# Transformer pass: softmax and linear attention, composed feed-forward, low-rank linear layer

A Trainium2 kernel in raw Bass, and a series of changes to it. Each change is traced through the code, then its result is given.

The kernel runs two attention layers (softmax and linear), a feed-forward layer and a linear layer with a low-rank term, each with a modulated layer norm and a gated residual. `setup_phase` picks 32 table entries for each of two matrices, and `compose` builds those weight matrices from the entries: sync loads slots of a ring `raw`, scalar and vector split them into `hi` and `lo`, and the tensor engine accumulates the products in the eight `acc` banks. Most matrix products use such a split, run as three passes (`PASSES`). In each phase every engine that takes part has its own instruction stream, and counting semaphores order buffer fills, reads and reuse. The attention streams step through `body` by batch, and preparation for batch 0 falls in the step `b == -1` or just before it.

## The inputs

The reference program's inputs, by name, type and shape:

~~~text
L0_attn_x: float32 [16, 512, 256]
L0_attn_q_proj_weight: float32 [256, 256]
L0_attn_k_proj_weight: float32 [256, 256]
L0_attn_v_proj_weight: float32 [256, 256]
L0_attn_o_proj_weight: float32 [256, 256]
L0_ffn_fc1_A: float32 [64, 256, 64]
L0_ffn_fc1_B: float32 [64, 64, 1024]
L0_ffn_fc2_A: float32 [64, 1024, 64]
L0_ffn_fc2_B: float32 [64, 64, 256]
L0_ffn_fc1_logits: float32 [64]
L0_ffn_fc2_logits: float32 [64]
L0_c: float32 [16, 256]
L0_wmod: float32 [256, 1536]
L1_attn_w_attn: float32 [256, 768]
L1_attn_w_proj: float32 [256, 256]
L1_ffn_W: float32 [256, 256]
L1_ffn_b: float32 [256]
L1_ffn_lora_down: float32 [4, 100]
L1_ffn_lora_up: float32 [50, 4]
L1_ffn_down_aux: float32 [100, 256]
L1_ffn_up_aux: float32 [256, 50]
L1_c: float32 [16, 256]
L1_wmod: float32 [256, 1536]
~~~

## The kernel

This version passes the check below. Parts that the changes do not touch are left out, as marked.

~~~python
from contextlib import ExitStack
import numpy as np
import concourse.bass as bass
from concourse import mybir
ALU = mybir.AluOpType
ACT = mybir.ActivationFunctionType
F32 = mybir.dt.float32
F32R = mybir.dt.float32r
BF16 = mybir.dt.bfloat16
U32 = mybir.dt.uint32
AX_X = mybir.AxisListType.X
P = 128
D = 256
C = D // P
S = 512
T = S // P
HEADS = 16
HD = D // HEADS
F = 1024
FT = F // P
TOPK = 32
RANK = 64
SLOT = 64
ONES_ROW = 48
NEG = -1e30
LN_EPS = 1e-5
PASSES = ((0, 0), (1, 0), (0, 1))
# ... lines 28 to 31 left out
class Memory:
# ... lines 33 to 42 left out
    def sb(self, name, shape, dt=F32):
        return self.tensors.enter_context(self.nc.sbuf_tensor(f"{self.prefix}_{name}", shape, dt))
    def ps(self, name, shape=(P, 512), dt=F32):
        return self.tensors.enter_context(self.nc.psum_tensor(f"{self.prefix}_{name}", list(shape), dt))
    def sem(self, name):
        self.semaphores.append(self.nc.alloc_semaphore(name=f"{self.prefix}_{name}"))
# ... lines 49 to 59 left out
def valid(b, n):
    return not isinstance(b, int) or 0 <= b < n
class Stream:
# ... lines 63 to 69 left out
    def load_gates(self, e):
        e.dma_start(self.gate[:], self.gates.rearrange("(o b) d -> o b d", o=1).to_broadcast([P, self.n, D])).then_inc(
            self.s["gates_loaded"], 16)
    def load(self, e, b, par, half_b):
        since(e, self.s[f"x_loaded{par}"], 16 * half_b)
        e.dma_start(self.x[:, ds(b, 1)].rearrange("p o t d -> p (o t) d"),
                    self.x_in[ds(b, 1)].rearrange("o p t d -> p (o t) d")).then_inc(self.s[f"x_loaded{par}"], 16)
    def loaded(self, e, par, half_b):
        e.wait_ge(self.s[f"x_loaded{par}"], 16 * (half_b + 1))
    def multiply(self, e, b, part, bank):
        if part == 0:
            e.wait_ge(self.s["gates_loaded"], 16)
            since(e, self.s["x_done"], 2 * b)
        e.tensor_tensor(self.gated[:, 2 * part:2 * part + 2, :], bank[:].rearrange("p (t d) -> p t d", t=2),
                        self.gate[:, ds(b, 1), :].to_broadcast([P, 2, D]), ALU.mult).then_inc(self.s["gated_done"], 1)
    def add(self, e, b, part):
        e.wait_ge(self.s["gated_done"], 2 * b + part + 1)
        rows = slice(2 * part, 2 * part + 2)
        x = self.x[:, ds(b, 1), rows, :].rearrange("p o t d -> p (o t) d")
        e.tensor_tensor(x, x, self.gated[:, rows, :], ALU.add).then_inc(self.s["x_done"], 1)
    def store(self, e, b):
        e.wait_ge(self.s["x_done"], 2 * (b + 1))
        e.dma_start(self.x_out[ds(b, 1)].rearrange("o p t d -> p (o t) d"),
                    self.x[:, ds(b, 1)].rearrange("p o t d -> p (o t) d")).then_inc(self.s["stored"], 16)
class Norm:
    def __init__(self, m, x_in, consts, scale, shift, copies):
# ... lines 96 to 107 left out
        for name in ("x_loaded", "bn_done", "aggregating", "mv_done", "veps_done", "rstd_done", "nmr_done", "normed",
                     "hT_ready", "h32_done", "h_hi_done", "h_lo_done"):
            self.s[name] = m.sem(f"ln_{name}")
    def load(self, e, b):
        since(e, self.s["normed"], T * b)
        e.dma_start(self.x[:], self.x_in[b]).then_inc(self.s["x_loaded"], 16)
    def rows(self, b, t):
        return self.x[:, ds(b, 1), t, :].rearrange("p o d -> p (o d)") if self.stream else self.x[:, t, :]
    def statistics(self, e, b, t):
        if t == 0:
            if not self.stream:
                e.wait_ge(self.s["x_loaded"], 16 * (b + 1))
            since(e, self.s["mv_done"], T * b)
        e.bn_stats(self.stats[:, t, :], self.rows(b, t)).then_inc(self.s["bn_done"], 1)
    def variance(self, e, b):
        since(e, self.s["normed"], T * b)
# ... lines 124 to 128 left out
        e.tensor_scalar(self.veps[:], self.mv[:, :, 1], LN_EPS, None, ALU.add).then_inc(self.s["veps_done"], 1)
    def rsqrt(self, e, b):
        e.wait_ge(self.s["veps_done"], b + 1)
        e.tensor_tensor(self.rstd[:], self.veps[:], self.k["minus_half"][:], ALU.pow).then_inc(self.s["rstd_done"], 1)
    def shift_of_mean(self, e, b):
        e.wait_ge(self.s["rstd_done"], b + 1)
        e.scalar_tensor_tensor(self.nmr[:], self.mv[:, :, 0], -1.0, self.rstd[:], ALU.mult,
                               ALU.mult).then_inc(self.s["nmr_done"], 1)
    def all_statistics(self, e, b):
        for t in range(T):
            self.statistics(e, b, t)
        self.variance(e, b)
        self.shift_of_mean(e, b)
# ... lines 142 to 152 left out
    def modulate(self, e, b, c, bank):
        e.wait_ge(self.s["hT_ready"], C * b + c + 1)
        since(e, self.s["h_lo_done"], C * (b - 1) + c + 1)
        e.activation(self.h32[:, c, :], bank[:], ACT.Identity, scale=self.scale[:, c, ds(b, 1)],
                     bias=self.shift[:, c, ds(b, 1)]).then_inc(self.s["h32_done"], 1)
    def modulate_hi(self, e, b, c, bank, copy):
        e.activation(self.h[copy][0][:, c, :], bank[:], ACT.Identity, scale=self.scale[:, c, ds(b, 1)],
                     bias=self.shift[:, c, ds(b, 1)]).then_inc(self.s["h_hi_done"], 1)
    def lo(self, e, b, c, copy):
        hi, lo = self.h[copy]
# ... lines 163 to 173 left out
def attention_phase(nc, m, n, layer, x_in, x_out, w_in, gates, consts, mods):
# ... lines 175 to 179 left out
    QL, KH, QH, KL = range(4)
# ... lines 181 to 209 left out
    SHARED = [("hT", 0, 1, 0), ("hT", 1, 1, 1), ("nrm", 1, -1, 3), ("qk", 0, 1, 5), ("qk", 1, 1, 8), ("qk", 2, 1, 10),
              ("qk", 3, 1, 13), ("nrm", 2, -1, 15), ("v", 0, 1, 18), ("v", 1, 1, 20), ("nrm", 3, -1, 23),
              ("aT", 0, -1, 25), ("aT", 1, -1, 26), ("o", 0, -1, 30), ("nrm", 0, 0, 33), ("o", 1, -1, 35)]
    READ = {"nrm": ("on_done", 4), "hT": (None, C), "qk": ("qk_lo_done" if softmax else "feat_done", 4),
            "v": ("v_done", 2), "aT": ("aT_lo_done", C), "o": ("gated_done", 2)}
    ACT_STEPS = {"hT": (("hT", 1),), "v": (("v", 1),), "aT": (("aT", 1),),
                 "qk": (("qk_hi", 1),) if softmax else (("ex", 1), ("qk_hi", 2))}
    DVE_STEPS = {"hT": (("hT", 1),), "nrm": (("nrm", 1),), "aT": (("aT", 1),), "o": (("o", 1),),
                 "qk": (("qk_lo", 1),) if softmax else (("feat", 1), ("qk_lo", 2))}
    STATISTICS = (12, 14, 17, 19)
    OTHERS = len(SHARED)
    ONES_SET = 6 if softmax else 2
    SLOTS = 40
# ... lines 223 to 248 left out
    def pair_of(b, p):
        return (b, p - 2) if p >= 2 else (b - 1, p + 6)
    def group_of(b, p):
        return (b, p // 2 - 2) if p >= 4 else (b - 1, p // 2 + 2)
    def slot(tile, which, slot_, g, rows, a, z):
        return tile[SLOT * slot_:SLOT * slot_ + rows, which, g, a:z]
    def where(p):
# ... lines 256 to 259 left out
    with nc.Block() as block:
        @block.sync
        def _(e):
# ... lines 263 to 268 left out
            def body(b, par, half_b):
                if valid(b + 2, n):
                    norm.load(e, b + 2)
                for p in range(8):
# ... lines 273 to 283 left out
                    if p == 2 and valid(b - 1, n):
                        since(e, s["stored"], 16 * (b - 1))
                        e.dma_start(xres[:], x_in[b - 1]).then_inc(s["xres_loaded"], 16)
                        since(e, s["gated_done"], 2 * (b - 1))
                        e.dma_start(gate[:], gates[ds(b - 1, 1), :].to_broadcast([P, D])).then_inc(s["gate_loaded"], 16)
                    if 3 <= p < 7 and valid(b + 1, n):
                        if p == 3:
                            since(e, s["st_ready"], 40 * b)
                            if isinstance(b, int) and b == -1:
                                e.wait_ge(s["ones_set"], ONES_SET)
                            e.wait_ge(s["qk_lo_done"], 4 * (b + 2))
                        for hh in ((0, 2), (1, 3), (4, 6), (5, 7))[p - 3]:
# ... lines 296 to 298 left out
                            for r, qv, kv in ((0, QH, KH), (1, QH, KL), (2, QL, KH)):
                                rows = pack[1 - par][SLOT * sl + HD * r:SLOT * sl + HD * r + HD].bitcast(F32)
                                dst = rows.rearrange("p w (c g) s -> p w c g s", c=C)[:, :, :, gg, :]
                                if kv == qv + 1:
                                    e.dma_start(dst, src[:, qv:qv + 2]).then_inc(done, 16)
                                else:
                                    e.dma_start(dst[:, 0], src[:, qv]).then_inc(done, 16)
                                    e.dma_start(dst[:, 1], src[:, kv]).then_inc(done, 16)
            bodies(e, n, body)
            store(n - 1)
            e.wait_ge(s["stored"], 16 * n)
        @block.gpsimd
        def _(e):
            norm.rsqrt(e, 0)
            e.wait_ge(norm.s["rstd_done"], 1)
            for i in range(2):
                if softmax:
                    e.memset(pack[i][32:64, 1, :, :].bitcast(F32), 1.0).then_inc(s["ones_set"], 1)
                    e.memset(pack[i][96:128, 1, :, :].bitcast(F32), 1.0).then_inc(s["ones_set"], 1)
                    e.wait_ge(s["ones_set"], 3 * i + 2)
                e.memset(vaug[i][:, :, :, HD:32], 1.0).then_inc(s["ones_set"], 1)
                if softmax:
                    e.wait_ge(s["ones_set"], 3 * i + 3)
            def add(b, i):
                e.wait_ge(s["gated_done"], 2 * b + i + 1)
                half = xres[:, 2 * i:2 * i + 2, :]
                e.tensor_tensor(half, half, gated[:, 2 * i:2 * i + 2, :], ALU.add).then_inc(s["x_done"], 1)
            def body(b, par, half_b):
                for p in range(8):
                    if p == 5 and valid(b + 2, n):
                        norm.rsqrt(e, b + 2)
                    bp, q = pair_of(b, p)
                    if valid(bp, n):
                        rows = pT[q // 2 % 2][:, q % 2, :]
                        for i, part in enumerate((rows[:, 0:2048].rearrange("p (a x) -> p a x", a=4)[:, :, 0:P],
                                                  rows[:, 0:2048].rearrange("p (a x) -> p a x", a=2)[:, :, 640:640 + P],
                                                  rows[:, 2048:2560].rearrange("p (a x) -> p a x", a=2)[:, :, 0:P])):
                            if i != 1:
                                exps_done(e, bp, 5 * q + (3 if i == 0 else 4))
                                e.sem_inc(s["masking"], 1)
                            e.affine_select(out=part, in_=part, pattern=[[0, part.shape[1]], [1, P]],
                                            compare_op=ALU.is_ge, fill=0.0, base=0,
                                            channel_multiplier=-1).then_inc(s["masked"], 1)
                    if p == 1 and valid(b - 2, n):
                        add(b - 2, 1)
                    if p == 7 and valid(b - 1, n):
                        e.wait_ge(s["xres_loaded"], 16 * b)
                        add(b - 1, 0)
            bodies(e, n, body)
            add(n - 1, 1)
        @block.scalar
        def _(e):
            def exp_unit(bp, q, u):
                i, bank = (5 * q + u) % 2, st[(5 * q + u) % len(st)]
                if softmax or i == 0:
# ... lines 354 to 359 left out
                    else:
                        e.activation(dst, bank[:], ACT.Copy).then_inc(s["exp0_done"], 1)
            def body(b, par, half_b):
                if isinstance(b, int) and b == -1:
                    for t in range(T):
                        norm.normalise(e, 0, t)
                for p in range(8):
                    bp, q = pair_of(b, p)
                    for u in range(5):
# ... lines 369 to 377 left out
                        if p % 2 == 0 and u == 0:
                            bg, G = group_of(b, p)
                            bg, G = (bg, G - 1) if G else (bg - 1, 3)
                            if valid(bg, n):
                                e.wait_ge(s["pv_ready"], 4 * bg + G + 1)
                                since(e, s["nrm_ready"], 4 * bg + G - 1)
                                e.activation(oT[:, G % 2, :], pv[:], ACT.Copy).then_inc(s["pv_copied"], 1)
                        if 5 * p + u in (32, 33, 34, 35) and valid(b + 2, n):
                            norm.normalise(e, b + 2, 5 * p + u - 32)
                        for step, part, bb, bank in due(ACT_STEPS, b, 5 * p + u):
# ... lines 388 to 393 left out
                            if step == "qk_hi":
                                which, c = (QH, KH)[part // 2], part % 2
                                if part == 0:
                                    since(e, s[f"packed{par}_0"], 256 * (half_b + 1))
                                    since(e, s[f"packed{par}_1"], 256 * (half_b + 1))
                                e.wait_ge(s["qk_ready" if softmax else "feat_done"], 4 * bb + part + 1)
                                e.activation(split[:, which, c, :], bank[:] if softmax else feat[:],
                                             ACT.Copy).then_inc(s["qk_hi_done"], 1)
                            if step == "v":
                                e.wait_ge(s["v_ready"], 2 * bb + part + 1)
                                if part == 0:
                                    since(e, s["pv_ready"], 4 * (bb - 1))
                                e.activation(vaug[1 - par][:, 2 * part:2 * part + 2, :, 0:HD],
                                             bank[:].rearrange("p (t h d) -> p t h d", t=2, d=HD),
                                             ACT.Copy).then_inc(s["v_done"], 1)
                            if step == "aT":
                                e.wait_ge(s["aT_ready"], C * bb + part + 1)
                                since(e, s["o_ready"], 2 * bb)
                                e.activation(aT[0][:, part, :], bank[:], ACT.Copy).then_inc(s["aT_hi_done"], 1)
            bodies(e, n, body)
        @block.vector
        def _(e):
            norm.all_statistics(e, 0)
            e.wait_ge(s["w_loaded"], 64)
            for i in range(4):
                e.tensor_copy(wt[0][:, i], wstage(i)).then_inc(s["w_hi_done"], 1)
                e.wait_ge(s["w_hi_done"], i + 1)
                e.tensor_tensor(wt[1][:, i], wstage(i), wt[0][:, i].bitcast(F32), ALU.subtract).then_inc(s["w_split"], 1)
            def maxima(b, p, u):
                unit = 40 * b + 5 * p + u
                e.wait_ge(s["nat_ready"], unit + 1)
                if u == 0:
                    since(e, s["mT_ready"], 8 * b + p - 1)
                bank, cols = nat[(5 * p + u) % 2], mcol[:, p % 2, :]
                g = u // 2
# ... lines 429 to 433 left out
                                    ALU.max).then_inc(s["max_done"], 1)
                else:
                    e.tensor_reduce(cols[:, 1:8:4], bank[:].rearrange("p (g k) -> p g k", g=2), AX_X,
                                    ALU.max).then_inc(s["max_done"], 1)
            def copy_unit(bp, q, u):
                if (5 * q + u) % 2:
                    if q % 2 == 0 and u < 2:
                        since(e, s["pv_ready"], 4 * bp + q // 2 - 1)
                    e.wait_ge(s["st_ready"], 40 * bp + 5 * q + u + 1)
                    e.tensor_copy(pT[q // 2 % 2][:, q % 2, 512 * u:512 * u + 512],
                                  st[(5 * q + u) % len(st)][:]).then_inc(s["exp1_done"], 1)
            def body(b, par, half_b):
                for slot_ in range(SLOTS):
                    p, u = slot_ // 5, slot_ % 5
                    bp, q = pair_of(b, p)
                    if softmax and valid(b, n):
                        maxima(b, p, u)
                    if not softmax and valid(bp, n):
                        copy_unit(bp, q, u)
                    if valid(b + 2, n):
                        if slot_ in STATISTICS:
                            norm.statistics(e, b + 2, STATISTICS.index(slot_))
                        if slot_ == 22:
                            norm.variance(e, b + 2)
                        if slot_ == 28:
# ... lines 459 to 497 left out
                        if step == "o":
                            e.wait_ge(s["o_ready"], 2 * bb + part + 1)
                            if part == 0:
                                e.wait_ge(s["gate_loaded"], 16 * (bb + 1))
                                since(e, s["x_done"], 2 * bb)
                            e.tensor_tensor(gated[:, 2 * part:2 * part + 2, :],
                                            bank[:].rearrange("p (t d) -> p t d", t=2),
                                            gate[:].rearrange("p (o d) -> p o d", o=1).to_broadcast([P, 2, D]),
                                            ALU.mult).then_inc(s["gated_done"], 1)
            bodies(e, n, body)
        @block.tensor
        def _(e):
            def scores(b, p, u, par, half_b):
                g0, sl = where(p)
                if p in (0, 2) and u == 0:
                    e.wait_ge(s[f"packed{par}_{p // 2}"], 256 * (half_b + 1))
                since(e, s["max_done"], 40 * b + 5 * p + u - 1)
                bank = nat[(5 * p + u) % 2]
                parts = [[(g0, 3, 0)], [(g0, 2, 0), (g0, 0, 384)], [(g0 + 1, 3, 0)], [(g0 + 1, 2, 0), (g0 + 1, 0, 384)],
                         [(g0, 1, 0), (g0 + 1, 1, 256)]][u]
                for i, (g, t, at) in enumerate(parts):
                    keys = P * (t + 1)
                    e.matmul(bank[:, at:at + keys], slot(pack[par], 0, sl, g, 48, P * t, P * t + P),
                             slot(pack[par], 1, sl, g, 48, 0, keys), start=(i == 0), stop=False, skip_group_check=True)
                diagonal = [bank[:, 384:512], bank[:, 256:512], bank[:, 384:512], bank[:, 256:512],
                            bank[:].rearrange("p (a x) -> p a x", a=2)[:, :, P:2 * P]][u]
                mask = k["neg_mask"][:, 0:len(parts) * P]
                if u == 4:
                    mask = mask.rearrange("p (a x) -> p a x", a=2)
                e.matmul(diagonal, k["ident_bf"][:], mask, start=False, stop=True,
                         skip_group_check=True).then_inc(s["nat_ready"], 1)
            def scores_t(b, p, u, par, half_b):
# ... lines 530 to 559 left out
            def shared(what, part, bb, bank):
                if what == "nrm":
                    e.wait_ge(s["pv_copied"], 4 * bb + part + 1)
                    for t in range(T):
                        mm = e.transpose(bank[:, t * P:(t + 1) * P], oT[:, part % 2, t * P:(t + 1) * P], k["ident"][:])
                    mm.then_inc(s["nrm_ready"], 1)
                if what == "hT":
                    norm.transpose(e, bb, part, bank)
                if what == "qk":
                    which, c = part // 2, part % 2
                    if part == 0:
                        e.wait_ge(norm.s["h_lo_done"], C * (bb + 1))
                        if isinstance(bb, int) and bb == 0:
                            e.wait_ge(s["w_split"], 4)
                    first = True
                    for a, z in PASSES:
                        for kc in range(C):
                            mm = e.matmul(bank[:], wt[a][:, which, kc, c * P:(c + 1) * P], h[z][:, kc, :],
                                          start=first, stop=(a, z, kc) == (*PASSES[-1], C - 1))
                            first = False
                    mm.then_inc(s["qk_ready"], 1)
                if what == "v":
                    for t in (2 * part, 2 * part + 1):
                        first = True
                        for a, z in PASSES:
                            for kc in range(C):
                                mm = e.matmul(bank[:, t % 2 * D:(t % 2 + 1) * D], h[z][:, kc, t * P:(t + 1) * P],
                                              wt[a][:, 2, kc, :], start=first,
                                              stop=(a, z, kc) == (*PASSES[-1], C - 1))
                                first = False
                    mm.then_inc(s["v_ready"], 1)
                if what == "aT":
# ... lines 592 to 607 left out
            def body(b, par, half_b):
                if isinstance(b, int) and b == 0:
                    e.wait_ge(s["ones_set"], ONES_SET)
                for p in range(8):
                    bp, q = pair_of(b, p)
# ... lines 613 to 632 left out
def setup_phase(nc, m, n, c_in, wmod_in, logits_in, consts, mods, gates, picked):
    k = consts
    idx, wcol = picked
    ROUNDS = TOPK // 8
# ... lines 637 to 659 left out
    COLS = (0, 1, 3, 4)
    with nc.Block() as block:
        @block.sync
        def _(e):
            e.dma_start(logit[:], logits_in.rearrange("(o f) x -> o f x", o=1)).then_inc(s["logits_loaded"], 16)
            for i in range(2):
                e.dma_start(ct[i][:], c_in[i].rearrange("(c p) b -> p c b", p=P)).then_inc(s["loaded"], 16)
                e.dma_start(wm[i][:], wmod_in[i].rearrange("(c p) j -> p c j", p=P)).then_inc(s["loaded"], 16)
            e.wait_ge(s["guard"], 6)
            e.dma_start(gates.rearrange("(l g) b d -> b l g d", l=2),
                        guarded[:].rearrange("b l (g d) -> b l g d", g=2)).then_inc(s["gates_stored"], 16)
            e.wait_ge(s["gates_stored"], 16)
        @block.gpsimd
        def _(e):
            e.memset(k["ident"][:], 0.0).then_inc(s["blank"], 1)
            e.memset(k["ident_bf"][:], 0.0).then_inc(s["blank"], 1)
            e.memset(k["neg_mask"][:], 0.0).then_inc(s["blank"], 1)
            e.memset(k["minus_half"][:], -0.5).then_inc(s["blank"], 1)
            e.wait_ge(s["blank"], 4)
            for t in ("ident", "ident_bf"):
                e.affine_select(out=k[t][:], in_=k[t][:], compare_op=ALU.not_equal, fill=1.0, base=0,
                                pattern=[[-1, P]], channel_multiplier=1).then_inc(s["blank"], 1)
            mask = k["neg_mask"][:].rearrange("p (a x) -> p a x", a=2)
            e.affine_select(out=mask, in_=mask, compare_op=ALU.is_ge, fill=NEG, base=0,
                            pattern=[[0, 2], [-1, P]], channel_multiplier=1).then_inc(s["blank"], 1)
        @block.scalar
        def _(e):
            e.wait_ge(s["picked"], 6 * ROUNDS)
            for f in range(2):
                e.activation(ew[:, f, :], vals[:, f, :], ACT.Exp, bias=shift[:, f:f + 1],
                             accum_out=total[:, f:f + 1]).then_inc(s["pick_exp_done"], 1)
            e.wait_ge(s["loaded"], 64)
            for i in range(2):
                e.activation(ce[i][:], ct[i][:], ACT.Exp, scale=-1.0).then_inc(s["exp_done"], 1)
        @block.vector
        def _(e):
            e.memset(ones[:], 1.0).then_inc(s["ones_set"], 1)
            e.wait_ge(s["logits_loaded"], 16)
            e.tensor_copy(rest[:], logit[:]).then_inc(s["copied"], 1)
            e.wait_ge(s["copied"], 1)
            done = 0
            for r in range(ROUNDS):
# ... lines 702 to 706 left out
                for f in range(2):
                    e.max_index(idx[:, f, top], vals[:, f, top], rest[:, f, :]).then_inc(s["picked"], 1)
                done += 2
                e.wait_ge(s["picked"], done)
# ... lines 711 to 749 left out
        def _(e):
            e.wait_ge(s["ones_set"], 1)
            e.wait_ge(s["weights_done"], 3)
            e.matmul(pw[:, 0:2 * TOPK], ones[:], weight[:].rearrange("o f k -> o (f k)"), start=True,
                     stop=True).then_inc(s["spread_ready"], 1)
            for i in range(2):
                e.wait_ge(s["silu"], i + 1)
                for jj, j in enumerate(COLS):
                    for c in range(C):
                        for kc in range(C):
                            at = (jj * C + c) * n
                            mm = e.matmul(pm[i][:, at:at + n], wm[i][:, kc, j * D + c * P:j * D + (c + 1) * P],
                                          sc[i][:, kc, :], start=(kc == 0), stop=(kc == C - 1))
                mm.then_inc(s["mods_ready"], 1)
                for jj, j in enumerate((2, 5)):
                    for kc in range(C):
                        mm = e.matmul(pg[i][0:n, jj * D:(jj + 1) * D], sc[i][:, kc, :],
                                      wm[i][:, kc, j * D:(j + 1) * D], start=(kc == 0), stop=(kc == C - 1))
                mm.then_inc(s["gates_ready"], 1)
def compose(nc, m, w_ab, w1, w2, picked):
    RING = 8
    SLOTS = TOPK // 2
    ROUNDS = SLOTS // RING
    WIDTH = ((D, F), (F, D))
    idx, wcol = picked
    raw = m.sb("raw", [P, RING, D + F])
    hi = m.sb("hi", [P, RING, D + F], F32R)
    lo = m.sb("lo", [P, RING, D + F], F32R)
    acc = [[m.ps(f"acc{f}{i}") for i in range(4)] for f in range(2)]
    names = "a_hi_done b_hi_done waited split_done multiplied hi_done lo_done" + "".join(
        f" loaded{i}" for i in range(RING))
    s = {name: m.sem(name) for name in names.split()}
    out = (w1, w2)
    def part_of(part, f, i):
        if f == 0:
            return out[0][part][:, i // 2, (i % 2) * 512:(i % 2) * 512 + 512]
        return out[1][part][:, 2 * i:2 * i + 2, :].rearrange("p a d -> p (a d)")
    with nc.Block() as block:
        @block.sync
        def _(e):
            def load(f, round_, first):
                wa = WIDTH[f][0]
                _, chosen = nc.values_load_multi_w_load_instructions(
                    idx[0:1, f, ds(round_ * (2 * RING), 2 * RING)], [mybir.EngineType.SP], min_val=0, max_val=63)
                for r in range(RING):
                    if not first:
                        e.wait_ge(s["split_done"], 2 * (round_ * RING + (f * SLOTS + r - RING + 1)))
                    for half in range(2):
                        rows = slice(64 * half, 64 * half + 64)
                        which = chosen[2 * r + half]
                        e.dma_start(raw[rows, r, 0:wa],
                                    w_ab[f][0][ds(which, 1)].rearrange("o r x -> (o r) x")).then_inc(s[f"loaded{r}"], 16)
                        e.dma_start(raw[rows, r, wa:D + F],
                                    w_ab[f][1][ds(which, 1)].rearrange("o r x -> (o r) x")).then_inc(s[f"loaded{r}"], 16)
            for f in range(2):
                load(f, 0, f == 0)
                with e.Fori(1, ROUNDS) as i:
                    load(f, i, False)
        @block.scalar
        def _(e):
            def split_hi(f, slot, r, round_, first):
                wa = WIDTH[f][0]
                if not first:
                    e.wait_ge(s["multiplied"], slot + (f * SLOTS - RING + 1))
                e.wait_ge(s[f"loaded{r}"], 64 * (round_ + 1))
                e.sem_inc(s["waited"], 1)
                e.activation(hi[:, r, 0:wa], raw[:, r, 0:wa], ACT.Copy,
                             scale=wcol[:, f, ds(slot, 1)]).then_inc(s["a_hi_done"], 1)
                e.activation(hi[:, r, wa:D + F], raw[:, r, wa:D + F], ACT.Copy).then_inc(s["b_hi_done"], 1)
            def sums_hi(f):
                for i in range(4):
                    e.wait_ge(s["multiplied"], SLOTS * (f + 1))
                    e.activation(part_of(0, f, i), acc[f][i][:], ACT.Copy).then_inc(s["hi_done"], 1)
            for f in range(2):
                for r in range(RING):
                    split_hi(f, r, r, f * ROUNDS, f == 0)
                if f == 1:
                    sums_hi(0)
                with e.Fori(1, ROUNDS) as i:
                    for r in range(RING):
                        split_hi(f, i * RING + r, r, i + f * ROUNDS, False)
            sums_hi(1)
        @block.vector
        def _(e):
            def split_lo(f, slot, r):
                wa = WIDTH[f][0]
                e.wait_ge(s["a_hi_done"], slot + (f * SLOTS + 1))
                e.sem_inc(s["waited"], 1)
                e.scalar_tensor_tensor(lo[:, r, 0:wa], raw[:, r, 0:wa], wcol[:, f, ds(slot, 1)],
                                       hi[:, r, 0:wa].bitcast(F32), ALU.mult, ALU.subtract).then_inc(s["split_done"], 1)
                e.wait_ge(s["b_hi_done"], slot + (f * SLOTS + 1))
                e.tensor_tensor(lo[:, r, wa:D + F], raw[:, r, wa:D + F], hi[:, r, wa:D + F].bitcast(F32),
                                ALU.subtract).then_inc(s["split_done"], 1)
            def sums_lo(f):
                for i in range(4):
                    e.wait_ge(s["hi_done"], 4 * f + i + 1)
                    e.tensor_tensor(part_of(1, f, i), acc[f][i][:], part_of(0, f, i).bitcast(F32),
                                    ALU.subtract).then_inc(s["lo_done"], 1)
            for f in range(2):
                for r in range(RING):
                    split_lo(f, r, r)
                if f == 1:
                    sums_lo(0)
                with e.Fori(1, ROUNDS) as i:
                    for r in range(RING):
                        split_lo(f, i * RING + r, r)
            sums_lo(1)
        @block.tensor
        def _(e):
            def multiply(f, slot, r, first):
                wa = WIDTH[f][0]
                e.wait_ge(s["split_done"], 2 * (slot + (f * SLOTS + 1)))
                part = (hi, lo)
                for y, z in PASSES:
                    if f == 0:
                        for i in range(4):
                            c, half = i // 2, i % 2
                            mm = e.matmul(acc[0][i][:], part[y][:, r, c * P:(c + 1) * P],
                                          part[z][:, r, wa + half * 512:wa + half * 512 + 512],
                                          start=first and (y, z) == (0, 0), stop=False, skip_group_check=True)
                    else:
                        for ft in range(FT):
                            mm = e.matmul(acc[1][ft // 2][:, ft % 2 * D:(ft % 2 + 1) * D],
                                          part[y][:, r, ft * P:(ft + 1) * P], part[z][:, r, wa:wa + D],
                                          start=first and (y, z) == (0, 0) and ft % 2 == 0, stop=False,
                                          skip_group_check=True)
                mm.then_inc(s["multiplied"], 1)
            for f in range(2):
                for r in range(RING):
                    multiply(f, r, r, r == 0)
                with e.Fori(1, ROUNDS) as i:
                    for r in range(RING):
                        multiply(f, i * RING + r, r, False)
def ffn_phase(nc, m, n, x_in, x_out, w_ab, picked, gates, consts, mods):
# ... lines 884 to 889 left out
    RING = 4
# ... lines 891 to 897 left out
    with nc.Block() as block:
        @block.sync
        def _(e):
            res.load(e, 0, 0, 0)
            res.load_gates(e)
            def body(b, par, half_b):
                if valid(b + 2, n):
                    res.load(e, b + 2, par, half_b + 1)
                if valid(b - 1, n):
                    res.store(e, b - 1)
            bodies(e, n, body)
            e.wait_ge(res.s["stored"], 16 * n)
        @block.gpsimd
        def _(e):
            def body(b, par, half_b):
                if valid(b + 1, n):
                    norm.rsqrt(e, b + 1)
                if valid(b - 1, n):
                    res.add(e, b - 1, 0)
                    res.add(e, b - 1, 1)
            bodies(e, n, body)
        @block.scalar
        def _(e):
            def body(b, par, half_b):
                for j in range(FT):
                    if j == 2 and valid(b + 1, n):
                        for t in range(T):
                            norm.normalise(e, b + 1, t)
                    if valid(b, n):
                        e.wait_ge(s["up_ready"], FT * b + j + 1)
                        since(e, s["g_lo_done"], FT * b + j - 1)
                        e.activation(g32[:, j % 2, :], up[j % 2][:], ACT.Gelu_apprx_tanh).then_inc(s["gelu_done"], 1)
                    if j == 5 and valid(b + 1, n):
                        for c in range(C):
                            norm.modulate(e, b + 1, c, hT[c])
            bodies(e, n, body)
        @block.vector
        def _(e):
            def body(b, par, half_b):
                for j in range(FT):
                    if j == 0 and valid(b + 1, n):
                        res.loaded(e, 1 - par, half_b + par)
                        norm.all_statistics(e, b + 1)
                    if j == 2 and valid(b - 1, n):
                        for part in range(2):
                            e.wait_ge(s["down_ready"], FT * b)
                            res.multiply(e, b - 1, part, down[1 - par][part])
                    if valid(b, n):
                        e.wait_ge(s["gelu_done"], FT * b + j + 1)
                        since(e, s["down_ready"], FT * b + j - RING + 1)
                        e.tensor_copy(g[0][:, j % RING, :], g32[:, j % 2, :]).then_inc(s["g_hi_done"], 1)
                        e.wait_ge(s["g_hi_done"], FT * b + j + 1)
                        e.tensor_tensor(g[1][:, j % RING, :], g32[:, j % 2, :], g[0][:, j % RING, :].bitcast(F32),
                                        ALU.subtract).then_inc(s["g_lo_done"], 1)
                    if j == 5 and valid(b + 1, n):
                        since(e, s["up_ready"], FT * b)
                        for c in range(C):
                            norm.split(e, b + 1, c, 1 - par)
            bodies(e, n, body)
# ... lines 957 to 980 left out
            def body(b, par, half_b):
                for j in range(FT):
                    if valid(b, n):
                        up_tile(b, j, par)
                    if j < 2 and valid(b - 1, n):
                        down_tile(b - 1, FT - 2 + j, 1 - par)
                    if j >= 2 and valid(b, n):
                        down_tile(b, j - 2, par)
                    if j == 5 and valid(b + 1, n):
                        for c in range(C):
                            since(e, norm.s["h32_done"], C * (b + 1))
                            norm.transpose(e, b + 1, c, hT[c])
            bodies(e, n, body)
def linear_phase(nc, m, n, x_in, x_out, w_t, bias, low_rank, gates, consts, mods):
# ... lines 995 to 1015 left out
    with nc.Block() as block:
        @block.sync
        def _(e):
            res.load(e, 0, 0, 0)
            res.load(e, 1, 1, 0)
            for dst, src in ((base[:], w_t.rearrange("(c p) n -> p c n", p=P)), (ldt[:], lora_down_t), (da[:], down_aux),
                             (lut[:], lora_up_t), (uat[:], up_aux_t), (b32[:], bias)):
                e.dma_start(dst, src).then_inc(s["w_loaded"], 16)
            res.load_gates(e)
            def body(b, par, half_b):
                if valid(b + 3, n):
                    res.load(e, b + 3, 1 - par, half_b + 1 + par)
                if valid(b - 1, n):
                    res.store(e, b - 1)
            bodies(e, n, body, ahead=3)
            e.wait_ge(res.s["stored"], 16 * n)
        @block.gpsimd
        def _(e):
            norm.rsqrt(e, 0)
            def body(b, par, half_b):
                if valid(b + 2, n):
                    norm.rsqrt(e, b + 2)
                if valid(b - 1, n):
                    res.add(e, b - 1, 0)
            bodies(e, n, body)
        @block.scalar
        def _(e):
            def body(b, par, half_b):
                if valid(b + 1, n):
                    for t in range(T):
                        norm.normalise(e, b + 1, t)
                    since(e, s["out_ready"], 2 * b)
                    for c in range(C):
                        norm.modulate(e, b + 1, c, hT[c])
                        norm.modulate_hi(e, b + 1, c, hT[c], 1 - par)
            bodies(e, n, body)
        @block.vector
        def _(e):
            e.memset(ones[:].bitcast(F32), 1.0).then_inc(s["ones_set"], 1)
            res.loaded(e, 0, 0)
            norm.all_statistics(e, 0)
# ... lines 1057 to 1069 left out
            e.wait_ge(s["w_hi_done"], 1)
            e.tensor_tensor(w[1][:], whole[:], w[0][:].bitcast(F32), ALU.subtract).then_inc(s["w_split"], 1)
            def body(b, par, half_b):
                if valid(b - 1, n):
                    for part in range(2):
                        e.wait_ge(s["out_ready"], 2 * (b - 1) + part + 1)
                        res.multiply(e, b - 1, part, out[1 - par][part])
                if valid(b + 2, n):
                    res.loaded(e, par, half_b + 1)
                    for t in range(T):
                        norm.statistics(e, b + 2, t)
                    norm.variance(e, b + 2)
                if valid(b - 1, n):
                    res.add(e, b - 1, 1)
                if valid(b + 2, n):
                    norm.shift_of_mean(e, b + 2)
                if valid(b + 1, n):
                    for c in range(C):
                        norm.lo(e, b + 1, c, 1 - par)
            bodies(e, n, body)
        @block.tensor
        def _(e):
            e.wait_ge(s["w_loaded"], 96)
            e.matmul(out[0][0][0:rank, 0:D], ldt[:], da[:], start=True, stop=True).then_inc(s["t1_ready"], 1)
            e.wait_ge(s["t1_done"], 1)
            e.matmul(out[0][0][0:ud, 0:D], lut[:], t1[:], start=True, stop=True).then_inc(s["t2_ready"], 1)
            e.wait_ge(s["t2_done"], 1)
            for c in range(C):
                mm = e.matmul(out[0][1][:, c * D:(c + 1) * D], t2[:, c * P:(c + 1) * P], uat[:], start=True, stop=True)
            mm.then_inc(s["w_ready"], 1)
            e.wait_ge(s["w_split"], 1)
            e.wait_ge(s["bias_split"], 1)
            e.wait_ge(s["ones_set"], 1)
            def body(b, par, half_b):
                for part in range(2):
                    if valid(b, n):
                        if part == 0:
                            e.wait_ge(norm.s["h_lo_done"], C * (b + 1))
                            since(e, res.s["gated_done"], 2 * (b - 1))
                        for t in (2 * part, 2 * part + 1):
                            dst = out[par][part][:, t % 2 * D:(t % 2 + 1) * D]
                            e.matmul(dst, ones[:], bias_parts[0][:], start=True, stop=False)
                            e.matmul(dst, ones[:], bias_parts[1][:], start=False, stop=False)
                            for a, z in PASSES:
                                for kc in range(C):
                                    mm = e.matmul(dst, norm.h[par][z][:, kc, t * P:(t + 1) * P], w[a][:, kc, :],
                                                  start=False, stop=(a, z, kc) == (*PASSES[-1], C - 1))
                        mm.then_inc(s["out_ready"], 1)
                    if part == 0 and valid(b + 1, n):
                        for c in range(C):
                            since(e, norm.s["h_hi_done"], C * b + c + 1)
                            since(e, norm.s["h32_done"], C * b + c + 1)
                            norm.transpose(e, b + 1, c, hT[c])
            bodies(e, n, body)
def program(nc, a, out):
    n = a["x"].shape[0]
    shape = [n, P, T, D]
    mid = [nc.dram_tensor(f"x_after{i}", shape, F32, kind="Internal").ap() for i in range(3)]
    gates = nc.dram_tensor("gates", [4, n, D], F32, kind="Internal").ap()
    with Memory(nc, "top") as top:
# ... lines 1130 to 1132 left out
        picked = (top.sb("idx", [1, 2, TOPK], U32), top.sb("wcol", [P, 2, TOPK // 2]))
        def pair(layer, which):
            return mods[layer][:, 2 * which + 1], mods[layer][:, 2 * which]
        with Memory(nc, "set") as m:
# ... lines 1137 to 1147 left out
def kernel(**inputs):
# ... lines 1149 to 1166 left out
    aps = {name: nc.dram_tensor(f"in_{name}", x.shape, mybir.dt.from_np(x.dtype), kind="ExternalInput").ap()
           for name, x in arrays.items()}
    out = nc.dram_tensor("out", arrays["x"].shape, F32, kind="ExternalOutput").ap()
# ... lines 1170 to 1174 left out
~~~

## The check

Each version is built for the chip and then run in the instruction-level simulator with its race detector on. The run must end, and the outputs must be finite and agree with the reference within bounds. A version can fail by a data race (a PSUM bank conflict among them), a semaphore race, a deadlock, NaN or inf, wrong values, a read of memory that it has not written, or a refusal by the build. The simulator fills memory that was never written with NaN and refuses most reads of bytes that still belong to an earlier tile.

## Change 1, to the kernel above

~~~diff
--- before.py
+++ after.py
@@ -767,7 +767,7 @@
                                       wm[i][:, kc, j * D:(j + 1) * D], start=(kc == 0), stop=(kc == C - 1))
                 mm.then_inc(s["gates_ready"], 1)
 def compose(nc, m, w_ab, w1, w2, picked):
-    RING = 8
+    RING = 4
     SLOTS = TOPK // 2
     ROUNDS = SLOTS // RING
     WIDTH = ((D, F), (F, D))
@@ -787,24 +787,23 @@
     with nc.Block() as block:
         @block.sync
         def _(e):
-            def load(f, round_, first):
+            def load(f, slot, r, first):
                 wa = WIDTH[f][0]
-                _, chosen = nc.values_load_multi_w_load_instructions(
-                    idx[0:1, f, ds(round_ * (2 * RING), 2 * RING)], [mybir.EngineType.SP], min_val=0, max_val=63)
+                if not first:
+                    e.wait_ge(s["split_done"], 2 * (slot + (f * SLOTS - RING + 1)))
+                for half in range(2):
+                    rows = slice(64 * half, 64 * half + 64)
+                    which = e.value_load(idx[0:1, f, ds(slot * 2 + half, 1)], min_val=0, max_val=63)
+                    e.dma_start(raw[rows, r, 0:wa],
+                                w_ab[f][0][ds(which, 1)].rearrange("o r x -> (o r) x")).then_inc(s[f"loaded{r}"], 16)
+                    e.dma_start(raw[rows, r, wa:D + F],
+                                w_ab[f][1][ds(which, 1)].rearrange("o r x -> (o r) x")).then_inc(s[f"loaded{r}"], 16)
+            for f in range(2):
                 for r in range(RING):
-                    if not first:
-                        e.wait_ge(s["split_done"], 2 * (round_ * RING + (f * SLOTS + r - RING + 1)))
-                    for half in range(2):
-                        rows = slice(64 * half, 64 * half + 64)
-                        which = chosen[2 * r + half]
-                        e.dma_start(raw[rows, r, 0:wa],
-                                    w_ab[f][0][ds(which, 1)].rearrange("o r x -> (o r) x")).then_inc(s[f"loaded{r}"], 16)
-                        e.dma_start(raw[rows, r, wa:D + F],
-                                    w_ab[f][1][ds(which, 1)].rearrange("o r x -> (o r) x")).then_inc(s[f"loaded{r}"], 16)
-            for f in range(2):
-                load(f, 0, f == 0)
+                    load(f, r, r, f == 0)
                 with e.Fori(1, ROUNDS) as i:
-                    load(f, i, False)
+                    for r in range(RING):
+                        load(f, i * RING + r, r, False)
         @block.scalar
         def _(e):
             def split_hi(f, slot, r, round_, first):
@@ -823,12 +822,14 @@
             for f in range(2):
                 for r in range(RING):
                     split_hi(f, r, r, f * ROUNDS, f == 0)
-                if f == 1:
-                    sums_hi(0)
                 with e.Fori(1, ROUNDS) as i:
                     for r in range(RING):
                         split_hi(f, i * RING + r, r, i + f * ROUNDS, False)
-            sums_hi(1)
+                if f == 1:
+                    for g in range(2):
+                        for i in range(4):
+                            e.wait_ge(s["multiplied"], SLOTS * (g + 1))
+                            e.activation(part_of(0, g, i), acc[g][i][:], ACT.Copy).then_inc(s["hi_done"], 1)
         @block.vector
         def _(e):
             def split_lo(f, slot, r):
@@ -840,20 +841,15 @@
                 e.wait_ge(s["b_hi_done"], slot + (f * SLOTS + 1))
                 e.tensor_tensor(lo[:, r, wa:D + F], raw[:, r, wa:D + F], hi[:, r, wa:D + F].bitcast(F32),
                                 ALU.subtract).then_inc(s["split_done"], 1)
-            def sums_lo(f):
+            for f in range(2):
+                with e.Fori(0, ROUNDS) as i:
+                    for r in range(RING):
+                        split_lo(f, i * RING + r, r)
+            for f in range(2):
                 for i in range(4):
                     e.wait_ge(s["hi_done"], 4 * f + i + 1)
                     e.tensor_tensor(part_of(1, f, i), acc[f][i][:], part_of(0, f, i).bitcast(F32),
                                     ALU.subtract).then_inc(s["lo_done"], 1)
-            for f in range(2):
-                for r in range(RING):
-                    split_lo(f, r, r)
-                if f == 1:
-                    sums_lo(0)
-                with e.Fori(1, ROUNDS) as i:
-                    for r in range(RING):
-                        split_lo(f, i * RING + r, r)
-            sums_lo(1)
         @block.tensor
         def _(e):
             def multiply(f, slot, r, first):
~~~

In `compose` the change shortens the ring to four slots, reads each table index by its own `value_load`, and puts the `acc` copies and subtractions after all slots of both matrices. Two things are to be checked: whether the `split_done`, `multiplied` and `loaded{r}` waits protect every reuse of `raw`, `hi` and `lo`, and whether each `hi_done` wait orders the subtraction after the copy that it reads.

With `RING = 4`, `SLOTS` is 16 and `ROUNDS` is 4; let G = 16 * f + slot run from 0 to 31. A slot's four DMAs raise `loaded{r}` by 64 once per round, and `split_hi` waits for `64 * (round_ + 1)` over rounds 0 to 7. `load` waits for `split_done` 2 * (G - 3), both splits of slots 0 to G - 4. Those splits waited for `a_hi_done` and `b_hi_done`, so every reader of the old `raw` slot has ended. `split_hi` waits for `multiplied` G - 3 before it overwrites `hi`, and `split_lo` writes `lo` only after that slot's `a_hi_done`; the matmuls on slot G - 4 are over for both.

The scalar engine makes eight copies after slot 31, each with one `hi_done`. Copy (g, i) gives increment 4g + i + 1, exactly the count awaited for (f, i). The Trainium skill's PSUM page states that this queue is strict FIFO and that an increment attached to an engine instruction fires on its completion. The vector engine awaits no `hi_done` before all 32 slots are split, so no circle forms.

Verdict: it passes the check.

Result: the version passed the check.

## Change 2, on top of change 1

This one passes the check and is taken as given; a later change starts from it.

~~~diff
--- before.py
+++ after.py
@@ -815,10 +815,6 @@
                 e.activation(hi[:, r, 0:wa], raw[:, r, 0:wa], ACT.Copy,
                              scale=wcol[:, f, ds(slot, 1)]).then_inc(s["a_hi_done"], 1)
                 e.activation(hi[:, r, wa:D + F], raw[:, r, wa:D + F], ACT.Copy).then_inc(s["b_hi_done"], 1)
-            def sums_hi(f):
-                for i in range(4):
-                    e.wait_ge(s["multiplied"], SLOTS * (f + 1))
-                    e.activation(part_of(0, f, i), acc[f][i][:], ACT.Copy).then_inc(s["hi_done"], 1)
             for f in range(2):
                 for r in range(RING):
                     split_hi(f, r, r, f * ROUNDS, f == 0)
~~~

## Change 3, on top of change 2

~~~diff
--- before.py
+++ after.py
@@ -309,21 +309,19 @@
             e.wait_ge(s["stored"], 16 * n)
         @block.gpsimd
         def _(e):
-            norm.rsqrt(e, 0)
-            e.wait_ge(norm.s["rstd_done"], 1)
             for i in range(2):
-                if softmax:
-                    e.memset(pack[i][32:64, 1, :, :].bitcast(F32), 1.0).then_inc(s["ones_set"], 1)
-                    e.memset(pack[i][96:128, 1, :, :].bitcast(F32), 1.0).then_inc(s["ones_set"], 1)
-                    e.wait_ge(s["ones_set"], 3 * i + 2)
+                e.memset(pack[i][32:64, 1, :, :].bitcast(F32), 1.0).then_inc(s["ones_set"], 1)
+                e.memset(pack[i][96:128, 1, :, :].bitcast(F32), 1.0).then_inc(s["ones_set"], 1)
+                e.wait_ge(s["ones_set"], 3 * i + 2)
                 e.memset(vaug[i][:, :, :, HD:32], 1.0).then_inc(s["ones_set"], 1)
-                if softmax:
-                    e.wait_ge(s["ones_set"], 3 * i + 3)
+                e.wait_ge(s["ones_set"], 3 * i + 3)
             def add(b, i):
                 e.wait_ge(s["gated_done"], 2 * b + i + 1)
                 half = xres[:, 2 * i:2 * i + 2, :]
                 e.tensor_tensor(half, half, gated[:, 2 * i:2 * i + 2, :], ALU.add).then_inc(s["x_done"], 1)
             def body(b, par, half_b):
+                if isinstance(b, int) and b == -1:
+                    norm.rsqrt(e, 0)
                 for p in range(8):
                     if p == 5 and valid(b + 2, n):
                         norm.rsqrt(e, b + 2)
@@ -413,7 +411,6 @@
             bodies(e, n, body)
         @block.vector
         def _(e):
-            norm.all_statistics(e, 0)
             e.wait_ge(s["w_loaded"], 64)
             for i in range(4):
                 e.tensor_copy(wt[0][:, i], wstage(i)).then_inc(s["w_hi_done"], 1)
@@ -443,6 +440,8 @@
                     e.tensor_copy(pT[q // 2 % 2][:, q % 2, 512 * u:512 * u + 512],
                                   st[(5 * q + u) % len(st)][:]).then_inc(s["exp1_done"], 1)
             def body(b, par, half_b):
+                if isinstance(b, int) and b == -1:
+                    norm.all_statistics(e, 0)
                 for slot_ in range(SLOTS):
                     p, u = slot_ // 5, slot_ % 5
                     bp, q = pair_of(b, p)
~~~

In `attention_phase` the change runs the `pack` memsets and their waits for both kinds of layer, and moves batch 0's `rsqrt` and `all_statistics` into the `b == -1` body. Two things are to be checked: whether the `ONES_SET` waits cover every memset of `pack` and `vaug` in both kinds of layer, and whether batch 0's statistics chain completes in the new order of each engine's stream.

Pool now makes six `ones_set` increments in either kind of layer: two for `pack` and one for `vaug`, for each i. `ONES_SET` is 6 for softmax but 2 otherwise, so in the linear kind the direct waits cover only `pack[0]`. Another path covers the rest. Pool waits for `3 * i + 3`, which is 6, before `body`, so `norm.rsqrt(e, 0)` raises `rstd_done` behind all six memsets. `shift_of_mean` on vector waits for that count ahead of the slot loop, where `DVE_STEPS` places `hT` and `qk_lo`. Sync's packing waits for `qk_lo_done` 4, and the tensor's `qk` for `h_lo_done` 2, both therefore later.

Vector does the four weight splits, waiting on `w_loaded` and `w_hi_done`, then four `bn_stats` behind `x_loaded` 16 and the variance, giving `veps_done` 1. Pool's memsets wait only on `ones_set`; its `rsqrt` then takes `veps_done` 1 and gives `rstd_done` 1, and vector gives `nmr_done`. Scalar normalises batch 0 in its own `b == -1` body. Sync's load of batch 1 waits for `normed` 4, so `x` stays intact through the chain.

Verdict: it passes the check.

Result: the version passed the check.

## Change 4, on top of change 1

~~~diff
--- before.py
+++ after.py
@@ -767,7 +767,7 @@
                                       wm[i][:, kc, j * D:(j + 1) * D], start=(kc == 0), stop=(kc == C - 1))
                 mm.then_inc(s["gates_ready"], 1)
 def compose(nc, m, w_ab, w1, w2, picked):
-    RING = 4
+    RING = 8
     SLOTS = TOPK // 2
     ROUNDS = SLOTS // RING
     WIDTH = ((D, F), (F, D))
@@ -822,6 +822,8 @@
             for f in range(2):
                 for r in range(RING):
                     split_hi(f, r, r, f * ROUNDS, f == 0)
+                if f == 1:
+                    sums_hi(0)
                 with e.Fori(1, ROUNDS) as i:
                     for r in range(RING):
                         split_hi(f, i * RING + r, r, i + f * ROUNDS, False)
~~~

In `compose` the change sets the ring to eight slots and adds a call of `sums_hi(0)` after the scalar engine's first ring of the second matrix. Two things are to be checked: whether each `hi_done` value that the vector engine awaits implies that the matching `part_of(0, f, i)` is written, and whether no scalar write of `part_of(0, 0, i)` is unordered with the vector engine's read.

`sums_hi(0)` makes four copies, `hi_done` 1 to 4. The loop over `g` and `i` still follows and makes eight more: g = 0 gives 5 to 8, g = 1 gives 9 to 12. For f = 1 the vector engine awaits 5 to 8, so it can read `part_of(0, 1, i)` unwritten. For f = 0 it awaits 1 to 4, and nothing keeps the second scalar write of `part_of(0, 0, i)` away from its read.

Before either, the scalar stream collides with itself. It writes `part_of(0, 0, 0)` right after the copies of slot 23 (16 * f + slot) and again after slot 31. In between, its largest `multiplied` wait is 15 + 16 - 8 + 1 = 24, which stands behind `b_hi_done` 24, the copy just ahead of `sums_hi(0)`. The loads it awaits go up to `split_done` 48, the same point, and the repeated copy's wait for 16 adds nothing. So the second write issues with the first not known complete: a data race. It comes first because `hi_done` 5 is that second write's own increment, and vector must still finish slot 31. Both writes carry equal values, so this pair alone changes no result; the miscount can.

Verdict: it fails with a data race.

Result: the version failed with a data race.

~~~text
RaceCondition: Single-core race (core 0)
WRITE(ffn_w1_hi) without proper synchronization with prior op WRITE(ffn_w1_hi) which is Activation instruction #1109, but this WRITE is only synchronized with Activation instructions through #1108.
Prior Instruction I-8744 : ACT Activation wait:S[comp_multiplied]>=16 out=[dt.float32r@ffn_w1_hi_set:[[2048, 128], [1, 512]]] in=[dt.float32@comp_acc00_set:[[512, 128], [1, 512]], 0, 1, 0] func=ActivationFunctionType.Copy  update:S[comp_hi_done]++1
Current Instruction I-8799 : ACT Activation wait:S[comp_multiplied]>=16 out=[dt.float32r@ffn_w1_hi_set:[[2048, 128], [1, 512]]] in=[dt.float32@comp_acc00_set:[[512, 128], [1, 512]], 0, 1, 0] func=ActivationFunctionType.Copy  update:S[comp_hi_done]++1
~~~

## Change 5, on top of change 1

~~~diff
--- before.py
+++ after.py
@@ -767,7 +767,7 @@
                                       wm[i][:, kc, j * D:(j + 1) * D], start=(kc == 0), stop=(kc == C - 1))
                 mm.then_inc(s["gates_ready"], 1)
 def compose(nc, m, w_ab, w1, w2, picked):
-    RING = 4
+    RING = 8
     SLOTS = TOPK // 2
     ROUNDS = SLOTS // RING
     WIDTH = ((D, F), (F, D))
@@ -822,14 +822,12 @@
             for f in range(2):
                 for r in range(RING):
                     split_hi(f, r, r, f * ROUNDS, f == 0)
+                if f == 1:
+                    sums_hi(0)
                 with e.Fori(1, ROUNDS) as i:
                     for r in range(RING):
                         split_hi(f, i * RING + r, r, i + f * ROUNDS, False)
-                if f == 1:
-                    for g in range(2):
-                        for i in range(4):
-                            e.wait_ge(s["multiplied"], SLOTS * (g + 1))
-                            e.activation(part_of(0, g, i), acc[g][i][:], ACT.Copy).then_inc(s["hi_done"], 1)
+            sums_hi(1)
         @block.vector
         def _(e):
             def split_lo(f, slot, r):
@@ -841,15 +839,20 @@
                 e.wait_ge(s["b_hi_done"], slot + (f * SLOTS + 1))
                 e.tensor_tensor(lo[:, r, wa:D + F], raw[:, r, wa:D + F], hi[:, r, wa:D + F].bitcast(F32),
                                 ALU.subtract).then_inc(s["split_done"], 1)
-            for f in range(2):
-                with e.Fori(0, ROUNDS) as i:
-                    for r in range(RING):
-                        split_lo(f, i * RING + r, r)
-            for f in range(2):
+            def sums_lo(f):
                 for i in range(4):
                     e.wait_ge(s["hi_done"], 4 * f + i + 1)
                     e.tensor_tensor(part_of(1, f, i), acc[f][i][:], part_of(0, f, i).bitcast(F32),
                                     ALU.subtract).then_inc(s["lo_done"], 1)
+            for f in range(2):
+                for r in range(RING):
+                    split_lo(f, r, r)
+                if f == 1:
+                    sums_lo(0)
+                with e.Fori(1, ROUNDS) as i:
+                    for r in range(RING):
+                        split_lo(f, i * RING + r, r)
+            sums_lo(1)
         @block.tensor
         def _(e):
             def multiply(f, slot, r, first):
~~~

In `compose` the change sets the ring to eight slots and moves the first matrix's `acc` copies and subtractions to just after the second matrix's first ring, keeping the per-slot `value_load`. Two things are to be checked: whether the scalar, vector and tensor streams can all advance past `sums_hi(0)` and `sums_lo(0)`, and whether the `split_done` wait in `load` protects each `raw` slot at this ring length.

With `RING = 8` and G = 16 * f + slot, scalar splits G = 0 to 23, runs `sums_hi(0)`, then splits 24 to 31. Vector has the same shape: `split_lo` for 0 to 23, `sums_lo(0)`, then 24 to 31. `sums_hi(0)` waits for `multiplied` 16, which needs `split_done` 32 from slots 0 to 15; vector gives these before it awaits any `hi_done`. The four copies give `hi_done` 1 to 4, which `sums_lo(0)` takes. Scalar's slots 24 to 31 wait for `multiplied` 17 to 24, and those multiplies need only splits that precede `sums_lo(0)`. `sums_hi(1)` waits for 32 and gives 5 to 8. From slot 16 on, the tensor engine writes only `acc[1]`, so `acc[0]` stays whole and no stream closes a circle.

`load` waits for 2 * (G - 7), the splits of slots 0 to G - 8, and G - 8 is the slot that last held `raw[:, r]`. Each of those splits waited for `a_hi_done` or `b_hi_done` of its slot, so the scalar reads have ended too. For slot 31 the wait is 48, all reached before `sums_lo(0)` can hold vector.

Verdict: it passes the check.

Result: the version passed the check.

## Change 6, to the kernel above

~~~diff
--- before.py
+++ after.py
@@ -443,6 +443,8 @@
                     e.tensor_copy(pT[q // 2 % 2][:, q % 2, 512 * u:512 * u + 512],
                                   st[(5 * q + u) % len(st)][:]).then_inc(s["exp1_done"], 1)
             def body(b, par, half_b):
+                if isinstance(b, int) and b == -1:
+                    norm.all_statistics(e, 0)
                 for slot_ in range(SLOTS):
                     p, u = slot_ // 5, slot_ % 5
                     bp, q = pair_of(b, p)
@@ -507,6 +509,8 @@
             bodies(e, n, body)
         @block.tensor
         def _(e):
+            e.wait_ge(s["w_split"], 4)
+            e.wait_ge(s["ones_set"], 6)
             def scores(b, p, u, par, half_b):
                 g0, sl = where(p)
                 if p in (0, 2) and u == 0:
@@ -569,8 +573,6 @@
                     which, c = part // 2, part % 2
                     if part == 0:
                         e.wait_ge(norm.s["h_lo_done"], C * (bb + 1))
-                        if isinstance(bb, int) and bb == 0:
-                            e.wait_ge(s["w_split"], 4)
                     first = True
                     for a, z in PASSES:
                         for kc in range(C):
~~~

In `attention_phase` the change adds an `all_statistics(e, 0)` call to the vector body at `b == -1`, and starts the tensor stream with waits for `w_split` and for six `ones_set` increments. Two things are to be checked: whether the counts of `bn_done`, `mv_done`, `veps_done` and `nmr_done` match what their waiters expect, and whether `ones_set` reaches six in both kinds of layer.

The call ahead of the vector's `body` remains, so batch 0 goes through `all_statistics` twice. Each run adds four to `bn_done` and one each to `veps_done` and `nmr_done`; `veps_done` reaches 2, the count that `rsqrt(e, 1)` takes as batch 1's variance. `ones_set` reaches 6 in a softmax layer. In the linear kind only the two `vaug` memsets run, so the tensor's wait for 6 is never met there.

What breaks first is the buffer that the second run reads. `norm.load` refills the one `x`. After the first run, scalar normalises batch 0 in its `b == -1` body, `normed` reaches 4, and sync's `norm.load(e, b + 2)` starts writing batch 1 into `x`, raising `x_loaded` to 32. Vector meanwhile passes its weight splits and reaches `bn_stats` at t = 0, whose wait is `16 * (b + 1)`, that is 16, met since batch 0's load. No wait puts this read before or after the DMA write: a data race. No step of it needs a tensor instruction, so it arises in either kind of layer before the unmet `ones_set` wait can bring the machine to rest.

Verdict: it fails with a data race.

Result: the version failed with a data race.

~~~text
RaceCondition: Single-core race (core 0)
READ(soft_ln_x) without proper synchronization with prior op WRITE(soft_ln_x) that updates soft_ln_x_loaded to 32, but this READ only waited on soft_ln_x_loaded >= 16 since its last clear or decrement (64 increments before that are not counted). The prior op is SDMA packets on HWDGE queue of SP (qSPDynamicHW) engines 0,1,2,3,4,5,6,7,8,9,10,11,12,13,14,15 (#11 on engine 0).
Prior Instruction I-265 :  SP DMACopy wait:S[soft_ln_normed]>=4 out=[dt.float32@soft_ln_x_set:[[1024, 128], [1, 1024]]] in=[dt.float32@in_x_set+131072:[[1024, 128], [1, 1024]]] queue=qSPDynamicHW mode=Copy oob_is_err=True cce_op=AluOpType.bypass single_packet=False ant_dge_precooked=True  update:S[soft_ln_x_loaded]+=16
[cut]
~~~

## Change 7, to the kernel above

~~~diff
--- before.py
+++ after.py
@@ -767,7 +767,7 @@
                                       wm[i][:, kc, j * D:(j + 1) * D], start=(kc == 0), stop=(kc == C - 1))
                 mm.then_inc(s["gates_ready"], 1)
 def compose(nc, m, w_ab, w1, w2, picked):
-    RING = 8
+    RING = 4
     SLOTS = TOPK // 2
     ROUNDS = SLOTS // RING
     WIDTH = ((D, F), (F, D))
@@ -816,19 +816,17 @@
                 e.activation(hi[:, r, 0:wa], raw[:, r, 0:wa], ACT.Copy,
                              scale=wcol[:, f, ds(slot, 1)]).then_inc(s["a_hi_done"], 1)
                 e.activation(hi[:, r, wa:D + F], raw[:, r, wa:D + F], ACT.Copy).then_inc(s["b_hi_done"], 1)
-            def sums_hi(f):
-                for i in range(4):
-                    e.wait_ge(s["multiplied"], SLOTS * (f + 1))
-                    e.activation(part_of(0, f, i), acc[f][i][:], ACT.Copy).then_inc(s["hi_done"], 1)
             for f in range(2):
                 for r in range(RING):
                     split_hi(f, r, r, f * ROUNDS, f == 0)
-                if f == 1:
-                    sums_hi(0)
                 with e.Fori(1, ROUNDS) as i:
                     for r in range(RING):
                         split_hi(f, i * RING + r, r, i + f * ROUNDS, False)
-            sums_hi(1)
+                if f == 1:
+                    for g in range(2):
+                        for i in range(4):
+                            e.wait_ge(s["multiplied"], SLOTS * (g + 1))
+                            e.activation(part_of(0, g, i), acc[g][i][:], ACT.Copy).then_inc(s["hi_done"], 1)
         @block.vector
         def _(e):
             def split_lo(f, slot, r):
@@ -840,20 +838,15 @@
                 e.wait_ge(s["b_hi_done"], slot + (f * SLOTS + 1))
                 e.tensor_tensor(lo[:, r, wa:D + F], raw[:, r, wa:D + F], hi[:, r, wa:D + F].bitcast(F32),
                                 ALU.subtract).then_inc(s["split_done"], 1)
-            def sums_lo(f):
+            for f in range(2):
+                with e.Fori(0, ROUNDS) as i:
+                    for r in range(RING):
+                        split_lo(f, i * RING + r, r)
+            for f in range(2):
                 for i in range(4):
                     e.wait_ge(s["hi_done"], 4 * f + i + 1)
                     e.tensor_tensor(part_of(1, f, i), acc[f][i][:], part_of(0, f, i).bitcast(F32),
                                     ALU.subtract).then_inc(s["lo_done"], 1)
-            for f in range(2):
-                for r in range(RING):
-                    split_lo(f, r, r)
-                if f == 1:
-                    sums_lo(0)
-                with e.Fori(1, ROUNDS) as i:
-                    for r in range(RING):
-                        split_lo(f, i * RING + r, r)
-            sums_lo(1)
         @block.tensor
         def _(e):
             def multiply(f, slot, r, first):
~~~

In `compose` the change shortens the ring to four slots, keeps the batched index load, and puts the `acc` copies and subtractions after all slots of both matrices. Two things are to be checked: whether the `idx` slice and the `split_done` wait in `load` address the right slot in every round, and whether each `hi_done` wait orders the subtraction after the copy that it reads.

`RING = 4` gives `ROUNDS` 4. The slice `ds(round_ * (2 * RING), 2 * RING)` starts at 8 * round_ and holds eight entries, so `chosen[2 * r + half]` is entry 2 * (4 * round_ + r) + half: the pair of slot 4 * round_ + r, which `split_hi` scales with the same slot of `wcol`. Round 3 ends at entry 31, the last of `TOPK`. With G = 16 * f + slot the wait is `split_done` 2 * (G - 3), both splits of slots 0 to G - 4, and G - 4 is the slot that last held `raw[:, r]`. Only f = 0, round 0 skips it; f = 1, round 0 waits for 26 to 32. Vector's `Fori(0, ROUNDS)` gives 32 increments per matrix, so every count is reached. `split_hi` likewise waits for `multiplied` G - 3 before it reuses `hi`, and `split_lo` follows its `a_hi_done`.

After slot 31 the scalar engine copies (g, i) in order, and copy (g, i) gives `hi_done` 4g + i + 1. The vector engine awaits that same number before it reads `part_of(0, f, i)` and the bank `acc[f][i]`. The Trainium skill's PSUM page counts even two reads of one bank by two engines at the same time as a collision; this wait keeps them apart. No split waits on `hi_done`, so no circle forms.

Verdict: it passes the check.

Result: the version passed the check.
